# A change to a kernel

A Trainium2 kernel in raw Bass. Each change is traced through the code before it is run; then its result is given, and at the end why.

## The inputs

From the reference program:

~~~python
kernel_name = 'mk_seq_postln_d1_jaxref_r8_7c2ab9'
~~~

The reference program's inputs, by name, type and shape:

~~~text
L0_attn_x: float32 [8, 256, 256]
L0_attn_Wq: float32 [256, 256]
L0_attn_Wk: float32 [64, 256]
L0_attn_Wv: float32 [64, 256]
L0_attn_Wo: float32 [256, 256]
L0_ffn_gate_w: float32 [32, 256]
L0_ffn_w11: float32 [32, 128, 256]
L0_ffn_w33: float32 [32, 128, 256]
L0_ffn_w22: float32 [32, 256, 128]
L0_ffn_sw1: float32 [256, 256]
L0_ffn_sw2: float32 [256, 256]
L0_ffn_sw3: float32 [256, 256]
~~~

## The kernel

This version passes the check below. Parts that the changes do not touch are left out, as marked.

~~~python
from contextlib import ExitStack
import concourse.bass as bass
from concourse import mybir
F32 = mybir.dt.float32
F32R = mybir.dt.float32r
BF16 = mybir.dt.bfloat16
I32 = mybir.dt.int32
U32 = mybir.dt.uint32
ALU = mybir.AluOpType
ACT = mybir.ActivationFunctionType
AX = mybir.AxisListType
P = 128
BATCH, SEQ, DIM = 8, 256, 256
TOKENS = BATCH * SEQ
TILES = TOKENS // P
KC = DIM // P
HEADS, GROUPS, HD = 16, 4, 16
# ... lines 18 to 20 left out
EXPERTS, INTER = 32, 128
RGROUPS, TOPG, TOPK = 8, 4, 6
ROUTE_SCALE = 2.5
EPS = 1e-5
ROW = DIM + 2
REGION = TOKENS + P
SLOTS = TOKENS * TOPK // P + EXPERTS
# ... lines 28 to 34 stand in the diff
UNROLL = 8
C_ID, C_TRI, C_IOTA, C_REG, C_SLOT, C_END = 0, 128, 256, 288, 320, 321
def need(eng, semaphore, value):
    if not isinstance(value, int) or value > 0:
        eng.wait_ge(semaphore, value)
def need_apart(eng, semaphore, value, passed):
# ... lines 41 to 46 stand in the diff
        def sb(name, shape, dt=F32, where=ctx):
# ... lines 48 to 53 stand in the diff
        k_scratch = dram("k_scratch", [GROUPS, 4, HD, SEQ])
        routed = dram("routed", [EXPERTS * REGION + P, ROW])
        expert_out = dram("expert_out", [TOKENS * TOPK, DIM])
        x_sum = sb("x_sum", [P, TILES, DIM])
        x1T_all = sb("x1T_all", [P, KC, TOKENS])
        cst = sb("cst", [P, C_END])
        ident = cst[:, C_ID:C_ID + P]
# ... lines 61 to 64 left out
        wo_sb = sb("wo_sb", [P, GROUPS, DIM])
        gw_sb = sb("gw_sb", [P, KC, P])
        sw1_sb = sb("sw1_sb", [P, KC, DIM])
        sw3_sb = sb("sw3_sb", [P, KC, DIM])
        sw2_sb = sb("sw2_sb", [P, KC, DIM])
        attn_T = [sb(f"attn_T{i}", [P, GROUPS, SEQ]) for i in range(2)]
        resid = sb("resid", [P, 2, DIM])
        x1 = [sb(f"x1_{i}", [P, 2, DIM]) for i in range(2)]
        x1T = [sb(f"x1T_{i}", [P, KC, SEQ]) for i in range(2)]
        rows = sb("rows", [P, 2, TOPK, ROW])
        codes = sb("codes", [P, TILES, TOPK], I32)
        empty = sb("empty", [P, ROW])
        bn = sb("bn", [P, 2, 6])
        mv = sb("mv", [P, 2, 2])
        small = sb("small", [P, 8, 2])
# ... lines 80 to 105 left out
        before = sb("before", [P, EXPERTS])
# ... lines 107 to 109 left out
        slot_tab = sb("slot_tab", [1, 2, P], I32)
# ... lines 111 to 129 left out
        early.close()
        late = ctx
        out_t = out.rearrange("b s d -> (b s) d").rearrange("(t p) d -> t p d", p=P)
        w13_sb = sb("w13_sb", [P, EXPERTS, KC, 2 * INTER], F32, late)
        w2_sb = sb("w2_sb", [P, EXPERTS, DIM], F32, late)
# ... lines 135 to 148 stand in the diff
        late_loaded = sem("late_loaded")
        xt_loaded = [sem(f"xt_loaded{i}") for i in range(2)]
        xn_loaded = [sem(f"xn_loaded{i}") for i in range(2)]
        set_up = sem("set_up")
        pool_set_up = sem("pool_set_up")
        dve_passed, pool_passed, sp_passed = sem("dve_passed"), sem("pool_passed"), sem("sp_passed")
        q_projected, q_hi_ready, q_lo_ready = sem("q_projected"), sem("q_hi_ready"), sem("q_lo_ready")
        kv_projected, k_hi_ready, k_lo_ready = sem("kv_projected"), sem("k_hi_ready"), sem("k_lo_ready")
        v_copied = sem("v_copied")
        qk_stored = sem("qk_stored")
        qk_packed = [sem(f"qk_packed{i}") for i in range(2)]
        scores_ready, biased, probs_ready = sem("scores_ready"), sem("biased"), sem("probs_ready")
        pt_ready, pt_copied, pv_done = sem("pt_ready"), sem("pt_copied"), sem("pv_done")
        l_inv_ready, normed, wo_done = sem("l_inv_ready"), sem("normed"), sem("wo_done")
        ln_step, ln_root, x1_ready = sem("ln_step"), sem("ln_root"), sem("x1_ready")
        x1t_ready, x1t_copied, x1t_kept = sem("x1t_ready"), sem("x1t_copied"), sem("x1t_kept")
        logits_ready, gate_exp, gate_step, ranks_ready = (
            sem("logits_ready"), sem("gate_exp"), sem("gate_step"), sem("ranks_ready"))
        picks, first_copied = sem("picks"), sem("first_copied")
        rows_copied, scattered = sem("rows_copied"), sem("scattered")
        counts_ready, fin_step, slots_turned, tails_written = (
# ... lines 170 to 182 stand in the diff
            body(0, 0, 0, post=False, nxt=True)
            with eng.Fori(0, (BATCH - 2) // 2) as i:
                body(2 * i + 1, 1, i, post=True, nxt=True)
# ... lines 186 to 198 stand in the diff
            sp.dma_start(wk_sb[:], wk).then_inc(w_loaded, 16)
            sp.dma_start(wv_sb[:], wv).then_inc(w_loaded, 16)
            def load_xt(b, par):
                need(sp, kv_projected, b - 1)
                sp.dma_start(xt[par][:], xT[:, bass.ds(b * SEQ, SEQ)].rearrange("(c p) t -> p c t", p=P)
                             ).then_inc(xt_loaded[par], 16)
            def load_xn(b, par):
                need(sp, ln_step, LN_STEPS * (b - 2) + 1)
                sp.dma_start(xn[par][:], x[bass.ds(b * SEQ, SEQ), :].rearrange("(t p) d -> p t d", p=P)
                             ).then_inc(xn_loaded[par], 16)
            def pack(b, par, h):
                need_apart(sp, qk_packed[1 - par], 96 * (h + par), sp_passed)
# ... lines 211 to 224 left out
                src = q_scratch.rearrange("(i a) c d t -> a (c d) i t", a=2)
                for a in range(2):
                    for c1 in range(2):
                        r = 64 * a + 32 * c1
                        sp.dma_start(q_pack[par][r:r + 32].bitcast(F32), src[a]).then_inc(qk_packed[par], 16)
# ... lines 230 to 238 left out
            sp.dma_start(bias_sb[:], bias).then_inc(w_loaded, 16)
# ... lines 240 to 246 left out
            def keep_x1t(b, par):
                sp.wait_ge(x1t_copied, b + 1)
                sp.dma_start(x1T_all[:, :, bass.ds(b * SEQ, SEQ)], x1T[par][:]).then_inc(x1t_kept, 16)
            def body(b, par, h, post, nxt):
                if nxt:
                    if post:
                        load_xt(b + 1, 1 - par)
                    pack(b + 1, 1 - par, h + par)
                if post:
                    keep_x1t(b - 1, 1 - par)
                    if nxt:
                        load_xn(b + 1, 1 - par)
            attention_loop(sp, body)
            sp.wait_ge(ln_step, LN_STEPS * (BATCH - 1) + 1)
            sp.wait_ge(pv_done, 4 * BATCH)
            for c in range(4):
                e = slice(8 * c, 8 * c + 8)
                sp.dma_start(w13_sb[:, e], w13[:, e]).then_inc(late_loaded, 16)
            sp.dma_start(w2_sb[:], w2).then_inc(late_loaded, 16)
# ... lines 266 to 268 left out
            with sp.Fori(0, EXPERTS) as e:
                at = sp.value_load(tail_at[0:1, bass.ds(e, 1)], min_val=0, max_val=EXPERTS * REGION)
                sp.dma_start(routed[bass.ds(at, P), :], empty[:]).then_inc(tails_written, 16)
            sp.dma_start(routed[EXPERTS * REGION:EXPERTS * REGION + P, :], empty[:]).then_inc(tails_written, 16)
            sp.wait_ge(tails_written, 16 * (EXPERTS + 1))
            sp.wait_ge(scattered, 16 * 2 * TOPK * BATCH)
            sp.wait_ge(fin_step, 15)
# ... lines 276 to 311 stand in the diff
            def project_q(b, par, h):
                pe.wait_ge(xt_loaded[par], 16 * (h + 1))
                need(pe, q_lo_ready, b)
                need(pe, x1t_copied, b - 2)
                for m in range(2):
                    for c in range(KC):
                        last = pe.matmul(Q_BANK[:, SEQ * m:SEQ * m + SEQ], wq_sb[:, c, P * m:P * m + P],
                                         xt[par][:, c, :], start=(c == 0), stop=(c == KC - 1))
                last.then_inc(q_projected, 1)
            def project_kv(b, par):
                need(pe, picks, 2 * (b - 2))
                for c in range(KC):
                    pe.matmul(KV_BANK[0:GROUPS * HD, 0:SEQ], wk_sb[:, c, :], xt[par][:, c, :],
                              start=(c == 0), stop=(c == KC - 1))
                for t in range(2):
                    for c in range(KC):
                        last = pe.matmul(KV_BANK[:, SEQ + P * t:SEQ + P * t + P], xt[par][:, c, P * t:P * t + P],
                                         wv_sb[:, c, :], start=(c == 0), stop=(c == KC - 1))
                last.then_inc(kv_projected, 1)
# ... lines 331 to 339 left out
            def turn_probs(b, g, j):
# ... lines 341 to 345 left out
                if j < 2:
                    for r in (2 * j, 2 * j + 1):
                        for qb in range(2):
                            at = SEQ * (r % 2) + P * qb
                            last = pe.transpose(pb[:, at:at + P], probs[g % 2][qb][:, r, 0:P], ident)
                else:
                    for r in range(REP):
                        last = pe.transpose(pb[:, P * r:P * r + P], probs[g % 2][1][:, r, P:2 * P], ident)
                last.then_inc(pt_ready, 1)
            def values(b, par, g):
# ... lines 356 to 359 left out
                for bank_, lhs in ((O_BANK, v_sb[par]), (L_BANK, None)):
                    for kb, pT in ((0, pT0[g % 2]), (1, pT1[g % 2])):
                        for r in range(REP):
                            w = ones32[:] if lhs is None else lhs[:, kb, 32 * g:32 * g + 32]
                            last = pe.matmul(bank_[32 * r:32 * r + 32, P * kb:SEQ], w, pT[:, r, :],
                                             start=(kb == 0), stop=(kb == 1), skip_group_check=True)
                last.then_inc(pv_done, 1)
            def project_out(b, par):
                pe.wait_ge(normed, 4 * b + 4)
                pe.wait_ge(k_lo_ready, min(b + 3, BATCH) if isinstance(b, int) else b + 3)
                pe.wait_ge(v_copied, min(b + 3, BATCH) if isinstance(b, int) else b + 3)
                for t in range(2):
                    for g in range(GROUPS):
                        last = pe.matmul(KV_BANK[:, DIM * t:DIM * t + DIM], attn_T[par][:, g, P * t:P * t + P],
                                         wo_sb[:, g, :], start=(g == 0), stop=(g == GROUPS - 1))
                last.then_inc(wo_done, 1)
            def turn_x1(b, par):
                pe.wait_ge(x1_ready, 2 * b + 2)
                pe.wait_ge(q_lo_ready, min(b + 3, BATCH) if isinstance(b, int) else b + 3)
                for c in range(KC):
                    for t in range(2):
                        last = pe.transpose(Q_BANK[:, SEQ * c + P * t:SEQ * c + P * t + P],
                                            x1[par][:, t, P * c:P * c + P], ident)
                last.then_inc(x1t_ready, 1)
            def gate(b, par):
                pe.wait_ge(x1t_copied, b + 1)
                pe.wait_ge(ln_step, LN_STEPS * b + 1)
                for t in range(2):
                    for c in range(KC):
                        last = pe.matmul(KV_BANK[:, P * t:P * t + P], x1T[par][:, c, P * t:P * t + P],
                                         gw_sb[:, c, :], start=(c == 0), stop=(c == KC - 1))
                last.then_inc(logits_ready, 1)
            def ranks(b, par):
                pe.wait_ge(gate_step, GATE_STEPS * b + 22)
                for t in range(2):
                    at = KV_BANK[:, SEQ + EXPERTS * t:SEQ + EXPERTS * t + EXPERTS]
                    pe.matmul(at, tri[:], chosen[:, t, :], start=True, stop=False)
                    last = pe.matmul(at, ones_b[:], seen[par][t][:], start=False, stop=True)
                last.then_inc(ranks_ready, 1)
            def body(b, par, h, post, nxt):
                o = 1 - par
                for g in range(GROUPS):
                    for u in range(4):
                        if g < GROUPS - 1:
                            scores(b, par, h, g + 1, u)
                        elif nxt:
                            scores(b + 1, o, h + par, 0, u)
                        if u < 3:
                            turn_probs(b, g, u)
                        if g == 2 and u == 1 and post:
                            turn_x1(b - 1, o)
                    if g == 0:
                        if post:
                            values(b - 1, o, GROUPS - 1)
                        if nxt:
                            project_q(b + 1, o, h + par)
                            project_kv(b + 1, o)
                    if g == 1 and post:
                        project_out(b - 1, o)
                    if g == 2 and post:
                        gate(b - 1, o)
                    if g == 3 and post:
                        ranks(b - 1, o)
                    if g > 0:
                        values(b, par, g - 1)
# ... lines 425 to 436 left out
            pe.matmul(KV_BANK[:, 0:EXPERTS], ones_b[:], seen[0][0][:], start=True, stop=True).then_inc(counts_ready, 1)
            def shared(tb):
                n = 512
                for m in range(2):
                    need(pe, sh_act, 2 * tb - 1 + m)
                    for w, bk in ((sw1_sb, S_BANK[m]), (sw3_sb, T_BANK[m])):
                        for c in range(KC):
                            last = pe.matmul(bk[:], w[:, c, P * m:P * m + P], x1T_all[:, c, bass.ds(n * tb, n)],
                                             start=(c == 0), stop=(c == KC - 1))
                    last.then_inc(sh_up, 1)
                pe.wait_ge(sh_act, 2 * tb + 2)
                for t in range(4):
                    need(pe, sh_added, 4 * tb + t - 1)
                    for m in range(2):
                        last = pe.matmul((O_BANK, L_BANK)[t % 2][:, 0:DIM], sh_a[m][:, P * t:P * t + P],
                                         sw2_sb[:, m, :], start=(m == 0), stop=(m == 1))
                    last.then_inc(sh_down, 1)
            pe.wait_ge(x1t_kept, 16 * BATCH)
            shared(0)
            with pe.Fori(1, TOKENS // 512) as tb:
                shared(tb)
            pe.wait_ge(fin_step, 14)
            for k in range(2):
                last = pe.transpose(KV_BANK[0:1, P * k:P * k + P], fin[:, 6 + k:7 + k], ident)
            last.then_inc(slots_turned, 1)
# ... lines 462 to 506 stand in the diff
            def split_q(b):
                act.wait_ge(q_projected, b + 1)
                need(act, qk_stored, 128 * b)
                act.activation(q_hi[:].rearrange("p m t -> p (m t)"), Q_BANK[:], ACT.Copy, scale=QSCALE
                               ).then_inc(q_hi_ready, 1)
            def split_kv(b, par):
                act.wait_ge(kv_projected, b + 1)
                act.activation(k_hi[:], KV_BANK[0:GROUPS * HD, 0:SEQ], ACT.Copy).then_inc(k_hi_ready, 1)
                need(act, pv_done, 4 * (b - 1))
                act.activation(v_sb[par][:].rearrange("p t n -> p (t n)"), KV_BANK[:, SEQ:2 * SEQ], ACT.Copy
                               ).then_inc(v_copied, 1)
            def exps(b, g, u):
# ... lines 519 to 523 left out
                for r in range(2):
                    act.wait_ge(biased, 2 * unit + r + 1)
                    act.activation(probs[g % 2][qb][:, 2 * pair + r, :], s_neg[u][:, r, 0:n], ACT.Exp,
                                   bias=m_neg[:, u, r:r + 1], scale=-1.0).then_inc(probs_ready, 1)
# ... lines 528 to 537 left out
            def ln_first_root(b):
                act.wait_ge(ln_step, LN_STEPS * b + 6)
                act.activation(small[:, 1, :], small[:, 0, :], ACT.Ln).then_inc(ln_root, 1)
                act.wait_ge(ln_root, 2 * b + 1)
                act.activation(small[:, 2, :], small[:, 1, :], ACT.Exp, scale=-0.5).then_inc(ln_root, 1)
# ... lines 543 to 547 left out
            def gate_exps(b):
                act.wait_ge(logits_ready, b + 1)
                act.activation(e_neg[:], KV_BANK[:, 0:SEQ].rearrange("p (t e) -> p t e", e=P)[:, :, 0:EXPERTS],
                               ACT.Exp, scale=-1.0).then_inc(gate_exp, 1)
            def body(b, par, h, post, nxt):
                o = 1 - par
                for g in range(GROUPS):
                    if g == 2 and post:
                        ln_first_root(b - 1)
                    for u in range(4):
                        if g < GROUPS - 1:
                            exps(b, g + 1, u)
                        elif nxt:
                            exps(b + 1, 0, u)
                        if u < 3:
                            copy_pt(b, g, u)
                        if g == 2 and u == 1 and post:
                            copy_x1t(b - 1, o)
                    if g == 0 and nxt:
                        split_q(b + 1)
                        split_kv(b + 1, o)
                    if g == 2 and post:
                        gate_exps(b - 1)
# ... lines 571 to 574 left out
            attention_loop(act, body)
# ... lines 576 to 578 left out
            def shared(tb):
                for m in range(2):
                    act.wait_ge(sh_up, 2 * tb + m + 1)
                    need(act, sh_act, 2 * tb + m - 1)
                    act.activation(sh_g[m][:], S_BANK[m][:], ACT.Silu).then_inc(sh_silu, 1)
# ... lines 584 to 619 stand in the diff
            dve.memset(ones_b[:], 1.0).then_inc(set_up, 1)
            dve.memset(seen[0][0][:], 0.0).then_inc(set_up, 1)
            dve.memset(one_row[:], 1.0).then_inc(set_up, 1)
            for i in range(2):
                dve.memset(k_pack[i][P // 2:P, :, 0, :].bitcast(F32), 0.0).then_inc(set_up, 1)
# ... lines 625 to 627 left out
            def split_q(b):
                dve.wait_ge(q_hi_ready, b + 1)
                need(dve, qk_stored, 128 * b)
                dve.scalar_tensor_tensor(q_lo[:].rearrange("p m t -> p (m t)"), Q_BANK[:], QSCALE,
                                         q_hi[:].rearrange("p m t -> p (m t)").bitcast(F32),
                                         ALU.mult, ALU.subtract).then_inc(q_lo_ready, 1)
# ... lines 634 to 638 left out
            def bias_max(b, g, u):
# ... lines 640 to 644 left out
                for r in range(2):
                    dve.tensor_tensor_reduce(
                        out=s_neg[u][:, r, 0:n], in0=S_BANK[qb][:, n * r:n * r + n],
                        in1=bias_sb[:, REP * g + 2 * pair + r, SEQ - n:SEQ], scale=-1.0, scalar=BIG,
                        op0=ALU.add, op1=ALU.min, accum_out=m_neg[:, u, r:r + 1]).then_inc(biased, 1)
            def norm(b, par, g):
# ... lines 651 to 654 left out
                dve.reciprocal(l_inv[:], L_BANK[:, 0:SEQ]).then_inc(l_inv_ready, 1)
                dve.wait_ge(l_inv_ready, 4 * b + g + 1)
                dve.tensor_tensor(attn_T[par][:, g, :], O_BANK[:, 0:SEQ], l_inv[:], ALU.mult).then_inc(normed, 1)
            def ln_stats(b, par, h):
                n = LN_STEPS * b
# ... lines 660 to 662 left out
                dve.tensor_tensor(resid[:].rearrange("p t d -> p (t d)"), KV_BANK[:],
                                  xn[par][:].rearrange("p t d -> p (t d)"), ALU.add).then_inc(ln_step, 1)
                dve.wait_ge(ln_step, n + 1)
                for t in range(2):
                    dve.bn_stats(bn[:, t, :], resid[:, t, :]).then_inc(ln_step, 1)
                need_apart(dve, ln_step, n + 3, dve_passed)
                for t in range(2):
# ... lines 670 to 677 stand in the diff
                dve.wait_ge(semaphore, n + 2)
                dve.tensor_scalar(d, c, -0.5, 1.5, ALU.mult, ALU.add).then_inc(semaphore, 1)
                dve.wait_ge(semaphore, n + 3)
                dve.tensor_tensor(r, y, d, ALU.mult).then_inc(semaphore, 1)
# ... lines 682 to 688 stand in the diff
                    dve.tensor_scalar(x1[par][:, t, :], resid[:, t, :], mv[:, t, 0:1], small[:, 6, t:t + 1],
                                      ALU.subtract, ALU.mult).then_inc(x1_ready, 1)
            def router(b, par, part):
                n = GATE_STEPS * b
                done = [0]
# ... lines 694 to 696 left out
                def after(k):
                    need_apart(dve, gate_step, n + k, dve_passed)
                iota8 = iota[:, 0:RGROUPS]
                if part == 0:
                    dve.wait_ge(gate_exp, b + 1)
                    need(dve, gate_step, n)
                    op(1, dve.tensor_scalar(e_one[:], e_neg[:], 1.0, None, ALU.add))
# ... lines 704 to 768 left out
            def body(b, par, h, post, nxt):
                o = 1 - par
                for g in range(GROUPS):
                    if g == 2 and post:
                        ln_stats(b - 1, o, h - 1 + par)
                    for u in range(4):
                        if g < GROUPS - 1:
                            bias_max(b, g + 1, u)
                        elif nxt:
                            bias_max(b + 1, 0, u)
                        if g == 2 and u == 0 and post:
                            ln_apply(b - 1, o)
                        if g == 3 and u < 3 and post:
                            router(b - 1, o, u)
                    if g == 0:
                        if post:
                            norm(b - 1, o, GROUPS - 1)
                        if nxt:
                            split_q(b + 1)
                            split_k(b + 1)
                    if g > 0:
                        norm(b, par, g - 1)
                    if g == 3 and post:
                        router(b - 1, o, 3)
# ... lines 793 to 805 left out
            slot = cst[:, C_SLOT:C_SLOT + 1]
# ... lines 807 to 823 left out
            for k, f in enumerate(steps):
                need(dve, fin_step, k)
                f().then_inc(fin_step, 1)
            def shared(tb):
                for m in range(2):
                    dve.wait_ge(sh_silu, 2 * tb + m + 1)
                    need(dve, sh_down, 4 * tb)
                    dve.tensor_tensor(sh_a[m][:], T_BANK[m][:], sh_g[m][:], ALU.mult).then_inc(sh_act, 1)
                for t in range(4):
                    tile = x_sum[:, bass.ds(4 * tb + t, 1), :].rearrange("p a d -> p (a d)")
                    dve.wait_ge(sh_down, 4 * tb + t + 1)
                    dve.tensor_tensor(tile, (O_BANK, L_BANK)[t % 2][:, 0:DIM], tile, ALU.add).then_inc(sh_added, 1)
            dve.wait_ge(rows_copied, 4 * BATCH)
            shared(0)
            with dve.Fori(1, TOKENS // 512) as tb:
# ... lines 839 to 883 stand in the diff
            pool.memset(empty[:, DIM:DIM + 1].bitcast(I32), NO_ROW).then_inc(pool_set_up, 1)
            pool.memset(empty[:, DIM + 1:ROW], 0.0).then_inc(pool_set_up, 1)
            pool.iota(codes[:], [[P * TOPK, TILES], [1, TOPK]], base=0, channel_multiplier=TOPK
                      ).then_inc(pool_set_up, 1)
            def dispatch(b, par):
                need_apart(pool, x1_ready, 2 * b + 2, pool_passed)
                need_apart(pool, scattered, 16 * 2 * TOPK * b, pool_passed)
                pool.tensor_copy(x_sum[:, bass.ds(2 * b, 2), :], x1[par][:]).then_inc(rows_copied, 1)
                for t in range(2):
                    ins = pool.tensor_copy(rows[:, t, :, 0:DIM],
                                           x1[par][:, t, :].unsqueeze(1).to_broadcast([P, TOPK, DIM]))
# ... lines 895 to 898 left out
                pool.tensor_copy(rows[:, :, :, DIM:DIM + 1].bitcast(I32),
                                 codes[:, bass.ds(2 * b, 2), :].unsqueeze(3)).then_inc(rows_copied, 1)
                need_apart(pool, gate_step, GATE_STEPS * b + 18, pool_passed)
                pool.tensor_copy(rows[:, :, :, DIM + 1:ROW], weight[:].unsqueeze(3)).then_inc(rows_copied, 1)
                need_apart(pool, gate_step, GATE_STEPS * b + GATE_STEPS, pool_passed)
                need_apart(pool, rows_copied, 4 * b + 4, pool_passed)
                need_apart(pool, first_copied, b + 1, pool_passed)
                for t in range(2):
                    for j in range(TOPK):
                        pool.indirect_dma_start(
                            routed, bass.IndirectOffsetOnAxis(ap=position[:, t, j:j + 1], axis=0),
                            rows[:, t, j, :], None).then_inc(scattered, 16)
            pool.wait_ge(pool_set_up, 4)
            dispatch(0, 0)
            with pool.Fori(0, (BATCH - 2) // 2) as i:
# ... lines 914 to 928 stand in the diff
    c = np.zeros((P, C_END), np.float32)
    c[:, C_ID:C_ID + P] = np.eye(P)
    c[:, C_TRI:C_TRI + P] = np.triu(np.ones((P, P)), 1)
    c[:, C_IOTA:C_IOTA + EXPERTS] = np.arange(EXPERTS)
    c[:, C_REG:C_REG + EXPERTS] = np.arange(EXPERTS) * REGION
# ... lines 934 to 937 left out
    bias = -slopes[None, :, None] * root[:, None, :]
    return c, np.where(dist[:, None, :] >= 0, bias, np.float32(-1e30)).astype(np.float32)
def kernel(L0_attn_x, L0_attn_Wq, L0_attn_Wk, L0_attn_Wv, L0_attn_Wo, L0_ffn_gate_w,
# ... lines 941 to 954 left out
    consts, bias = _constants()
# ... lines 956 to 971 left out
~~~

## The check

Each version is built for the chip and then run in the instruction-level simulator with its race detector on. The run must end, and the outputs must be finite and agree with the reference within bounds. A version can fail by a data race, a semaphore race, a deadlock, NaN or inf, wrong values, a read of memory that it has not written, or a refusal by the build. The simulator fills memory that was never written with NaN and refuses most reads of bytes that still belong to an earlier tile.

## Change 1, to the kernel above

~~~diff
--- before.py
+++ after.py
@@ -28,7 +28,7 @@
 NO_ROW = 1 << 20
 LN_STEPS = 10
 GATE_STEPS = 24
-F_STEPS = 9
+F_STATS = 7
 W_LOADED = 16 * 10
 SET_UP = 9
 BIG = 3.0e38
@@ -41,6 +41,22 @@
     need(eng, semaphore, value)
     if not isinstance(value, int):
         eng.sem_inc(passed, 1)
+class Turn:
+    def __init__(self, eng, turn, slot=None):
+        keep = (lambda v: v) if isinstance(turn, int) else eng.snap
+        self.turn, self.slot = turn, slot
+        self.first = isinstance(turn, int) and turn == 0
+        self.counts = {-1: turn, 0: keep(turn + 1), 1: keep(turn + 2)}
+        self.counts16 = {d: keep(16 * self.counts[d]) for d in (-1, 0, 1)}
+    def exists(self, k, ahead):
+        at = self.slot if self.slot is not None else (k if self.first else UNROLL + k)
+        return 0 <= at + ahead < SLOTS
+    def wait(self, eng, semaphores, k, ahead, by=1, again=0):
+        at = k + ahead
+        d = at // UNROLL + again
+        if d < -1:
+            raise ValueError("not held in a register")
+        need(eng, semaphores[at % UNROLL], (self.counts16 if by == 16 else self.counts)[d])
 def build(nc, xT, x, wq, wk, wv, wo, bias, consts, gate_w, w13, w2, sw1, sw3, sw2, out):
     ctx, early = ExitStack(), ExitStack()
     with ctx:
@@ -48,6 +64,8 @@
             return where.enter_context(nc.sbuf_tensor(name, shape, dt))
         def sem(name):
             return ctx.enter_context(nc.semaphore(name))
+        def sems(name):
+            return [sem(f"{name}{k}") for k in range(UNROLL)]
         def dram(name, shape, dt=F32):
             return nc.dram_tensor(name, shape, dt, kind="Internal").ap()
         q_scratch = dram("q_scratch", [HEADS, 2, HD, SEQ])
@@ -135,14 +153,18 @@
         sh_g = [sb(f"sh_g{m}", [P, 512], F32, late) for m in range(2)]
         sh_a = [sb(f"sh_a{m}", [P, 512], F32, late) for m in range(2)]
         xg = [sb(f"xg{i}", [P, ROW], F32, late) for i in range(UNROLL)]
-        xgT = [sb(f"xgT{i}", [P, KC, P], F32, late) for i in range(2)]
-        eg = [sb(f"eg{i}", [P, INTER], F32, late) for i in range(2)]
+        xgT = [sb(f"xgT{i}", [P, KC, P], F32, late) for i in range(4)]
+        eg = [sb(f"eg{i}", [P, INTER], F32, late) for i in range(4)]
         ea = [sb(f"ea{i}", [P, INTER], F32, late) for i in range(2)]
         eaT = [sb(f"eaT{i}", [P, INTER], F32, late) for i in range(2)]
-        rows_y = [x1T_all[:, i, 0:TOPK * DIM] for i in range(2)]
-        y_sum = attn_T[1][:, 0, :]
-        f_out = [attn_T[0][:, i, :] for i in range(2)]
-        ey = [sb(f"ey{i}", [P, DIM], F32, late) for i in range(4)]
+        rows_y = [w13_sb[:, 3 * i:3 * i + 3].rearrange("p e c n -> p (e c n)") for i in range(4)]
+        f_out = w2_sb[:, 0:4].rearrange("p (k t) d -> p k t d", k=2)
+        f_resid = w2_sb[:, 4:6]
+        y_sum = w2_sb[:, 6, :]
+        f_bn = sb("f_bn", [P, 2, 2, 6])
+        f_mv = sb("f_mv", [P, 2, 2, 2])
+        f_small = sb("f_small", [P, 2, 8, 2])
+        ey = [rows[:, k // 4, k % 4, 0:DIM] for k in range(UNROLL)]
         bank = [ctx.enter_context(nc.psum_tensor(f"bank{i}", [P, 512], F32)) for i in range(8)]
         S_BANK, T_BANK, O_BANK, L_BANK, KV_BANK, Q_BANK = bank[0:2], bank[2:4], bank[4], bank[5], bank[6], bank[7]
         w_loaded = sem("w_loaded")
@@ -170,13 +192,13 @@
             sem("counts_ready"), sem("fin_step"), sem("slots_turned"), sem("tails_written"))
         sh_up, sh_silu, sh_act, sh_down, sh_added = (
             sem("sh_up"), sem("sh_silu"), sem("sh_act"), sem("sh_down"), sem("sh_added"))
-        xg_loaded = [sem(f"xg_loaded{i}") for i in range(UNROLL)]
-        xg_turned, xg_copied = sem("xg_turned"), sem("xg_copied")
-        gu_ready, e_silu, e_act = sem("gu_ready"), sem("e_silu"), sem("e_act")
-        ea_turned, ea_copied, e_down, ey_ready = sem("ea_turned"), sem("ea_copied"), sem("e_down"), sem("ey_ready")
-        ey_sent = [sem(f"ey_sent{i}") for i in range(4)]
-        yc_loaded = [sem(f"yc_loaded{i}") for i in range(2)]
-        f_step, f_root, f_done = sem("f_step"), sem("f_root"), sem("f_done")
+        xg_loaded, xg_turned, xg_copied = sems("xg_loaded"), sems("xg_turned"), sems("xg_copied")
+        gu_ready, e_silu, e_act = sems("gu_ready"), sems("e_silu"), sems("e_act")
+        ea_turned, ea_copied, e_down = sems("ea_turned"), sems("ea_copied"), sems("e_down")
+        ey_ready, ey_sent = sems("ey_ready"), sems("ey_sent")
+        y_loaded = [sem(f"y_loaded{i}") for i in range(4)]
+        f_summed, f_stat, f_root, f_fin, f_half, f_done = (
+            sem("f_summed"), sem("f_stat"), sem("f_root"), sem("f_fin"), sem("f_half"), sem("f_done"))
         out_stored = [sem(f"out_stored{i}") for i in range(2)]
         block = ctx.enter_context(nc.Block())
         def attention_loop(eng, body):
@@ -186,13 +208,20 @@
                 body(2 * i + 2, 0, i + 1, post=True, nxt=True)
             body(BATCH - 1, 1, (BATCH - 1) // 2, post=True, nxt=False)
         def slot_loop(eng, step):
-            for s in range(UNROLL):
-                step(s, s, 0)
+            for k in range(UNROLL):
+                step(k, Turn(eng, 0))
             with eng.Fori(1, SLOTS // UNROLL - 1) as i:
+                turn = Turn(eng, i)
                 for k in range(UNROLL):
-                    step(UNROLL * i + k, k, i)
+                    step(k, turn)
             for s in range(SLOTS - UNROLL, SLOTS + 2):
-                step(s, s % UNROLL, s // UNROLL)
+                step(s % UNROLL, Turn(eng, s // UNROLL, s))
+        def pair_loop(eng, body):
+            body(0, 0, 0)
+            with eng.Fori(0, (TILES // 2 - 2) // 2) as i:
+                body(2 * i + 1, 1, i)
+                body(2 * i + 2, 0, i + 1)
+            body(TILES // 2 - 1, 1, TILES // 4 - 1)
         @block.sync
         def _(sp):
             sp.dma_start(wq_sb[:], wq).then_inc(w_loaded, 16)
@@ -276,36 +305,45 @@
             def load_slot(s, k, turn):
                 at = sp.value_load(slot_tab[0:1, 0, bass.ds(s, 1)], min_val=0, max_val=EXPERTS * REGION)
                 if turn is not None:
-                    sp.wait_ge(ey_sent[k % 4], 16 * (turn * (UNROLL // 4) + k // 4 - 1))
+                    sp.wait_ge(ey_sent[k], turn)
                 sp.dma_start(xg[k][:], routed[bass.ds(at, P), :]).then_inc(xg_loaded[k], 16)
             sp.wait_ge(sh_added, 16)
             for k in range(UNROLL):
                 load_slot(k, k, None)
             with sp.Fori(1, SLOTS // UNROLL) as i:
+                sent = sp.snap(16 * i)
                 for k in range(UNROLL):
-                    load_slot(UNROLL * i + k, k, i)
-            for k in range(4):
-                sp.wait_ge(ey_sent[k], 16 * SLOTS // 4)
+                    load_slot(UNROLL * i + k, k, sent)
+            for k in range(UNROLL):
+                sp.wait_ge(ey_sent[k], 16 * SLOTS // UNROLL)
             y_view = expert_out.rearrange("(t p j) d -> t p (j d)", p=P, j=TOPK)
-            def load_y(t, k, again):
-                if again:
-                    sp.wait_ge(f_step, F_STEPS * (t - 2) + 1)
-                sp.dma_start(rows_y[k], y_view[bass.ds(t, 1)].rearrange("a p n -> (a p) n")
-                             ).then_inc(yc_loaded[k], 16)
-            def store(t, k):
-                sp.wait_ge(f_done, t + 1)
-                sp.dma_start(out_t[bass.ds(t, 1)].rearrange("a p d -> (a p) d"), f_out[k]
-                             ).then_inc(out_stored[k], 16)
+            def load_y(p, par, again=True):
+                for t in range(2):
+                    if again:
+                        if t == 0:
+                            sp.wait_ge(f_stat, F_STATS * (p - 2) + 1)
+                        else:
+                            sp.wait_ge(f_summed, p - 1)
+                    sp.dma_start(rows_y[2 * par + t], y_view[bass.ds(2 * p + t, 1)].rearrange("a p n -> (a p) n")
+                                 ).then_inc(y_loaded[2 * par + t], 16)
+            def store(p, par):
+                sp.wait_ge(f_half, p + 1)
+                sp.wait_ge(f_done, p + 1)
+                sp.dma_start(out_t[bass.ds(2 * p, 2)].rearrange("t p d -> p t d"), f_out[:, par]
+                             ).then_inc(out_stored[par], 16)
             load_y(0, 0, False)
             load_y(1, 1, False)
-            with sp.Fori(0, TILES // 2 - 1) as i:
-                for k in range(2):
-                    store(2 * i + k, k)
-                    load_y(2 * i + k + 2, k, True)
+            load_y(2, 0)
+            with sp.Fori(0, TILES // 4 - 2) as i:
+                load_y(2 * i + 3, 1)
+                store(2 * i, 0)
+                load_y(2 * i + 4, 0)
+                store(2 * i + 1, 1)
+            load_y(TILES // 2 - 1, 1)
+            for p in range(TILES // 2 - 4, TILES // 2):
+                store(p, p % 2)
             for k in range(2):
-                store(TILES - 2 + k, k)
-            for k in range(2):
-                sp.wait_ge(out_stored[k], 16 * TILES // 2)
+                sp.wait_ge(out_stored[k], 16 * TILES // 4)
         @block.tensor
         def _(pe):
             pe.wait_ge(w_loaded, W_LOADED)
@@ -462,45 +500,64 @@
             pe.wait_ge(fin_step, 15)
             pe.wait_ge(late_loaded, 16 * 5)
             pe.wait_ge(sh_added, TILES)
-            def turn_rows(s, k, turn):
-                pe.wait_ge(xg_loaded[k], 16 * (turn + 1))
-                need(pe, xg_copied, s - 1)
-                bk = (KV_BANK, Q_BANK)[k % 2]
+            def turn_rows(k, turn, ahead):
+                at = (k + ahead) % UNROLL
+                turn.wait(pe, xg_loaded, k, ahead, 16)
                 for c in range(KC):
-                    last = pe.transpose(bk[:, P * c:P * c + P], xg[k][:, P * c:P * c + P], ident)
-                last.then_inc(xg_turned, 1)
-            def gate_up(s, k):
-                e = pe.value_load(slot_tab[0:1, 1, bass.ds(s, 1)], min_val=0, max_val=EXPERTS - 1)
-                pe.wait_ge(xg_copied, s + 1)
-                need(pe, e_act, s - 1)
+                    last = pe.transpose((KV_BANK, Q_BANK)[at % 2][:, P * c:P * c + P],
+                                        xg[at][:, P * c:P * c + P], ident)
+                last.then_inc(xg_turned[at], 1)
+            def gate_up(k, turn, e):
+                turn.wait(pe, xg_copied, k, 0)
                 for c in range(KC):
-                    last = pe.matmul(S_BANK[k % 2][:, 0:2 * INTER], xgT[k % 2][:, c, :],
+                    last = pe.matmul(S_BANK[k % 2][:, 0:2 * INTER], xgT[k % 4][:, c, :],
                                      w13_sb[:, bass.ds(e, 1), c, :].rearrange("p a n -> p (a n)"),
                                      start=(c == 0), stop=(c == KC - 1))
-                last.then_inc(gu_ready, 1)
-                return e
-            def turn_act(s, k):
-                pe.wait_ge(e_act, s + 1)
-                need(pe, ea_copied, s - 1)
-                pe.transpose(T_BANK[k % 2][:, 0:P], ea[k % 2][:], ident).then_inc(ea_turned, 1)
-            def down(s, k, e=None):
-                e = pe.value_load(slot_tab[0:1, 1, bass.ds(s, 1)], min_val=0, max_val=EXPERTS - 1)
-                pe.wait_ge(ea_copied, s + 1)
-                need(pe, ey_ready, s - 1)
-                pe.matmul((O_BANK, L_BANK)[k % 2][:, 0:DIM], eaT[k % 2][:],
+                last.then_inc(gu_ready[k], 1)
+            def turn_act(k, turn):
+                at = (k - 1) % UNROLL
+                turn.wait(pe, e_act, k, -1)
+                pe.transpose(T_BANK[at % 2][:, 0:P], ea[at % 2][:], ident).then_inc(ea_turned[at], 1)
+            def down(k, turn, e):
+                at = (k - 2) % UNROLL
+                turn.wait(pe, ea_copied, k, -2)
+                if not turn.exists(k, 0):
+                    turn.wait(pe, ey_ready, k, -4)
+                pe.matmul((O_BANK, L_BANK)[at % 2][:, 0:DIM], eaT[at % 2][:],
                           w2_sb[:, bass.ds(e, 1), :].rearrange("p a n -> p (a n)"),
-                          start=True, stop=True).then_inc(e_down, 1)
-            def step(s, k, turn):
-                if not isinstance(s, int) or s < SLOTS:
-                    gate_up(s, k)
-                if not isinstance(s, int) or s + 1 < SLOTS:
-                    turn_rows(s + 1, (k + 1) % UNROLL, turn + (k + 1) // UNROLL)
-                if not isinstance(s, int) or s >= 2:
-                    down(s - 2, (k - 2) % UNROLL)
-                if not isinstance(s, int) or 1 <= s <= SLOTS:
-                    turn_act(s - 1, (k - 1) % UNROLL)
-            turn_rows(0, 0, 0)
+                          start=True, stop=True).then_inc(e_down[at], 1)
+            def expert_of(slot):
+                return pe.value_load(slot_tab[0:1, 1, bass.ds(slot, 1)], min_val=0, max_val=EXPERTS - 1)
+            experts = {}
+            def step(k, turn):
+                slot = UNROLL * turn.turn + k
+                if k == 0 and turn.exists(k, 0):
+                    experts.clear()
+                if turn.exists(k, 0):
+                    experts[k] = expert_of(slot)
+                    gate_up(k, turn, experts[k])
+                if turn.exists(k, 2):
+                    turn_rows(k, turn, 2)
+                if turn.exists(k, -2):
+                    if k < 2:
+                        e = expert_of(slot - 2)
+                    else:
+                        e = experts[k - 2]
+                    down(k, turn, e)
+                if turn.exists(k, -1):
+                    turn_act(k, turn)
+            for k in range(2):
+                turn_rows(k, Turn(pe, 0), 0)
             slot_loop(pe, step)
+            def final(p, par, h):
+                pe.wait_ge(y_loaded[2 * par + 1], 16 * (h + 1))
+                need(pe, f_done, p - 1)
+                tile = x_sum[:, bass.ds(2 * p + 1, 1), :].rearrange("p a d -> p (a d)")
+                for j in range(TOPK + 1):
+                    src = rows_y[2 * par + 1][:, DIM * j:DIM * j + DIM] if j < TOPK else tile
+                    last = pe.matmul(S_BANK[par][:, 0:DIM], ident, src, start=(j == 0), stop=(j == TOPK))
+                last.then_inc(f_summed, 1)
+            pair_loop(pe, final)
         @block.scalar
         def _(act):
             act.preload_act_table_set("natural_log_exp_and_others")
@@ -584,36 +641,48 @@
             shared(0)
             with act.Fori(1, TOKENS // 512) as tb:
                 shared(tb)
-            def step(s, k, turn):
-                loop = not isinstance(s, int)
-                if loop or s < SLOTS:
-                    act.wait_ge(gu_ready, s + 1)
-                    need(act, e_act, s - 1)
-                    act.activation(eg[k % 2][:], S_BANK[k % 2][:, 0:INTER], ACT.Silu).then_inc(e_silu, 1)
-                if loop or s + 1 < SLOTS:
-                    act.wait_ge(xg_turned, s + 2)
-                    need(act, gu_ready, s)
-                    act.activation(xgT[(k + 1) % 2][:].rearrange("p c t -> p (c t)"),
-                                   (KV_BANK, Q_BANK)[(k + 1) % 2][:, 0:DIM], ACT.Copy).then_inc(xg_copied, 1)
-                if loop or s >= 2:
-                    k2 = (k - 2) % UNROLL
-                    act.wait_ge(e_down, s - 1)
-                    turn2 = turn if k >= 2 else turn - 1
-                    need(act, ey_sent[k2 % 4], 16 * (2 * turn2 + k2 // 4))
-                    act.activation(ey[k2 % 4][:], (O_BANK, L_BANK)[k2 % 2][:, 0:DIM], ACT.Copy,
-                                   scale=xg[k2][:, DIM + 1:DIM + 2]).then_inc(ey_ready, 1)
-            act.wait_ge(xg_turned, 1)
-            act.activation(xgT[0][:].rearrange("p c t -> p (c t)"), KV_BANK[:, 0:DIM], ACT.Copy
-                           ).then_inc(xg_copied, 1)
+            def copy_rows(k, turn, ahead):
+                at = (k + ahead) % UNROLL
+                turn.wait(act, xg_turned, k, ahead)
+                act.activation(xgT[at % 4][:].rearrange("p c t -> p (c t)"),
+                               (KV_BANK, Q_BANK)[at % 2][:, 0:DIM], ACT.Copy).then_inc(xg_copied[at], 1)
+            def step(k, turn):
+                if k >= UNROLL - 2 and turn.exists(k, 0):
+                    turn.wait(act, ey_sent, k, 0, 16, again=-1)
+                if turn.exists(k, 0):
+                    turn.wait(act, gu_ready, k, 0)
+                    act.activation(eg[k % 4][:], S_BANK[k % 2][:, 0:INTER], ACT.Silu).then_inc(e_silu[k], 1)
+                if turn.exists(k, -2):
+                    at = (k - 2) % UNROLL
+                    turn.wait(act, e_down, k, -2)
+                    if k >= 2:
+                        turn.wait(act, ey_sent, k, -2, 16, again=-1)
+                    act.activation(ey[at], (O_BANK, L_BANK)[at % 2][:, 0:DIM], ACT.Copy,
+                                   scale=xg[at][:, DIM + 1:DIM + 2]).then_inc(ey_ready[at], 1)
+                if turn.exists(k, 2):
+                    copy_rows(k, turn, 2)
+            for k in range(2):
+                copy_rows(k, Turn(act, 0), 0)
             slot_loop(act, step)
-            def final_root(t):
-                act.wait_ge(f_step, F_STEPS * t + 5)
-                act.activation(small[:, 1, 0:1], small[:, 0, 0:1], ACT.Ln).then_inc(f_root, 1)
-                act.wait_ge(f_root, 2 * t + 1)
-                act.activation(small[:, 2, 0:1], small[:, 1, 0:1], ACT.Exp, scale=-0.5).then_inc(f_root, 1)
+            def final_apply(p, par, h):
+                act.wait_ge(f_fin, 5 * p + 5)
+                need(act, out_stored[par], 16 * h)
+                for t, src in enumerate((f_resid[:, par, :], S_BANK[par][:, 0:DIM])):
+                    last = act.activation(f_out[:, par, t, :], src, ACT.Identity, scale=f_small[:, par, 6, t:t + 1],
+                                          bias=f_small[:, par, 7, t:t + 1])
+                    if t == 0:
+                        last.then_inc(f_half, 1)
+                last.then_inc(f_done, 1)
+            def final(p, par, h):
+                act.wait_ge(f_stat, F_STATS * p + F_STATS)
+                act.activation(f_small[:, par, 1, :], f_small[:, par, 0, :], ACT.Ln).then_inc(f_root, 1)
+                act.wait_ge(f_root, 2 * p + 1)
+                act.activation(f_small[:, par, 2, :], f_small[:, par, 1, :], ACT.Exp, scale=-0.5).then_inc(f_root, 1)
+                if not isinstance(p, int) or p > 0:
+                    final_apply(p - 1, 1 - par, h - 1 + par)
             act.preload_act_table_set("natural_log_exp_and_others")
-            with act.Fori(0, TILES) as t:
-                final_root(t)
+            pair_loop(act, final)
+            final_apply(TILES // 2 - 1, 1, TILES // 4 - 1)
         @block.vector
         def _(dve):
             dve.memset(ones32[:], 1.0).then_inc(set_up, 1)
@@ -670,8 +739,8 @@
                     dve.bn_aggr(mv[:, t, :], bn[:, t, :]).then_inc(ln_step, 1)
                 dve.wait_ge(ln_step, n + 5)
                 dve.tensor_scalar(small[:, 0, :], mv[:, :, 1], EPS, None, ALU.add).then_inc(ln_step, 1)
-            def polish(semaphore, n, w):
-                v, y, a, c, d, r = (small[:, k, 0:w] for k in (0, 2, 3, 4, 5, 6))
+            def polish(semaphore, n, cols, w):
+                v, y, a, c, d, r = (cols[:, k, 0:w] for k in (0, 2, 3, 4, 5, 6))
                 dve.tensor_tensor(a, y, y, ALU.mult).then_inc(semaphore, 1)
                 dve.wait_ge(semaphore, n + 1)
                 dve.tensor_tensor(c, a, v, ALU.mult).then_inc(semaphore, 1)
@@ -682,7 +751,7 @@
                 dve.wait_ge(semaphore, n + 4)
             def ln_apply(b, par):
                 dve.wait_ge(ln_root, 2 * b + 2)
-                polish(ln_step, LN_STEPS * b + 6, 2)
+                polish(ln_step, LN_STEPS * b + 6, small, 2)
                 need(dve, x1t_ready, b)
                 need(dve, rows_copied, 4 * b)
                 for t in range(2):
@@ -839,45 +908,44 @@
                 shared(tb)
             dve.wait_ge(slots_turned, 1)
             dve.tensor_copy(slot_tab[0:1].rearrange("a k s -> a (k s)"), KV_BANK[0:1, 0:2 * P]).then_inc(fin_step, 1)
-            def step(s, k, turn):
-                loop = not isinstance(s, int)
-                if loop or s < SLOTS:
-                    dve.wait_ge(e_silu, s + 1)
-                    need(dve, ea_turned, s - 1)
-                    dve.tensor_tensor(ea[k % 2][:], S_BANK[k % 2][:, INTER:2 * INTER], eg[k % 2][:], ALU.mult
-                                      ).then_inc(e_act, 1)
-                if loop or 1 <= s <= SLOTS:
-                    k1 = (k - 1) % 2
-                    dve.wait_ge(ea_turned, s)
-                    need(dve, e_down, s - 2)
-                    dve.tensor_copy(eaT[k1][:], T_BANK[k1][:, 0:P]).then_inc(ea_copied, 1)
+            def step(k, turn):
+                if turn.exists(k, 0):
+                    turn.wait(dve, e_silu, k, 0)
+                    dve.tensor_tensor(ea[k % 2][:], S_BANK[k % 2][:, INTER:2 * INTER], eg[k % 4][:], ALU.mult
+                                      ).then_inc(e_act[k], 1)
+                if turn.exists(k, -1):
+                    at = (k - 1) % UNROLL
+                    turn.wait(dve, ea_turned, k, -1)
+                    dve.tensor_copy(eaT[at % 2][:], T_BANK[at % 2][:, 0:P]).then_inc(ea_copied[at], 1)
             slot_loop(dve, step)
-            def final(t, k, h):
-                n = F_STEPS * t
-                dve.wait_ge(yc_loaded[k], 16 * (h + 1))
-                need(dve, f_done, t)
-                need(dve, f_step, n)
-                dve.tensor_reduce(y_sum, rows_y[k].rearrange("p (j d) -> p d j", j=TOPK), AX.X, ALU.add
-                                  ).then_inc(f_step, 1)
-                dve.wait_ge(f_step, n + 1)
-                dve.tensor_tensor(resid[:, 0, :], y_sum, x_sum[:, bass.ds(t, 1), :].rearrange("p a d -> p (a d)"),
-                                  ALU.add).then_inc(f_step, 1)
-                dve.wait_ge(f_step, n + 2)
-                dve.bn_stats(bn[:, 0, :], resid[:, 0, :]).then_inc(f_step, 1)
-                need_apart(dve, f_step, n + 3, dve_passed)
-                dve.bn_aggr(mv[:, 0, :], bn[:, 0, :]).then_inc(f_step, 1)
-                dve.wait_ge(f_step, n + 4)
-                dve.tensor_scalar(small[:, 0, 0:1], mv[:, 0, 1:2], EPS, None, ALU.add).then_inc(f_step, 1)
-                dve.wait_ge(f_root, 2 * t + 2)
-                polish(f_step, n + 5, 1)
-                need(dve, out_stored[k], 16 * h)
-                dve.tensor_scalar(f_out[k], resid[:, 0, :], mv[:, 0, 0:1], small[:, 6, 0:1],
-                                  ALU.subtract, ALU.mult).then_inc(f_done, 1)
-            final(0, 0, 0)
-            final(1, 1, 0)
-            with dve.Fori(1, TILES // 2) as h:
-                for k in range(2):
-                    final(2 * h + k, k, h)
+            def final_stage2(p, par):
+                dve.wait_ge(f_root, 2 * p + 2)
+                polish(f_fin, 5 * p, f_small[:, par], 2)
+                dve.scalar_tensor_tensor(f_small[:, par, 7, :], f_mv[:, par, :, 0], -1.0, f_small[:, par, 6, :],
+                                         ALU.mult, ALU.mult).then_inc(f_fin, 1)
+            def final(p, par, h):
+                n = F_STATS * p
+                tile = x_sum[:, bass.ds(2 * p, 1), :].rearrange("p a d -> p (a d)")
+                dve.wait_ge(y_loaded[2 * par], 16 * (h + 1))
+                need(dve, f_stat, n)
+                dve.tensor_reduce(y_sum, rows_y[2 * par].rearrange("p (j d) -> p d j", j=TOPK), AX.X, ALU.add
+                                  ).then_inc(f_stat, 1)
+                dve.wait_ge(f_stat, n + 1)
+                need(dve, f_done, p - 1)
+                dve.tensor_tensor(f_resid[:, par, :], y_sum, tile, ALU.add).then_inc(f_stat, 1)
+                dve.wait_ge(f_summed, p + 1)
+                dve.bn_stats(f_bn[:, par, 1, :], S_BANK[par][:, 0:DIM]).then_inc(f_stat, 1)
+                dve.wait_ge(f_stat, n + 2)
+                dve.bn_stats(f_bn[:, par, 0, :], f_resid[:, par, :]).then_inc(f_stat, 1)
+                need_apart(dve, f_stat, n + 4, dve_passed)
+                for t in range(2):
+                    dve.bn_aggr(f_mv[:, par, t, :], f_bn[:, par, t, :]).then_inc(f_stat, 1)
+                dve.wait_ge(f_stat, n + 6)
+                dve.tensor_scalar(f_small[:, par, 0, :], f_mv[:, par, :, 1], EPS, None, ALU.add).then_inc(f_stat, 1)
+                if not isinstance(p, int) or p > 0:
+                    final_stage2(p - 1, 1 - par)
+            pair_loop(dve, final)
+            final_stage2(TILES // 2 - 1, 1)
         @block.gpsimd
         def _(pool):
             pool.memset(empty[:, 0:DIM], 0.0).then_inc(pool_set_up, 1)
@@ -914,15 +982,16 @@
                 dispatch(2 * i + 1, 1)
                 dispatch(2 * i + 2, 0)
             dispatch(BATCH - 1, 1)
-            def send(s, k):
-                need_apart(pool, ey_ready, s + 1, pool_passed)
+            def send(k, count):
+                need_apart(pool, ey_ready[k], count, pool_passed)
                 pool.indirect_dma_start(
                     expert_out, bass.IndirectOffsetOnAxis(ap=xg[k][:, DIM:DIM + 1].bitcast(I32), axis=0),
-                    ey[k % 4][:], None, bounds_check=TOKENS * TOPK - 1, oob_is_err=False
-                ).then_inc(ey_sent[k % 4], 16)
+                    ey[k], None, bounds_check=TOKENS * TOPK - 1, oob_is_err=False
+                ).then_inc(ey_sent[k], 16)
             with pool.Fori(0, SLOTS // UNROLL) as i:
+                count = pool.snap(i + 1)
                 for k in range(UNROLL):
-                    send(UNROLL * i + k, k)
+                    send(k, count)
 _OUT = (BATCH, SEQ, DIM)
 def _constants():
     import numpy as np
~~~

### Trace

1. The hunks, in the diff's order.
- Constants: `F_STEPS = 9` becomes `F_STATS = 7`.
- New class `Turn`: per-turn wait values for semaphores kept one per slot residue.
- New `sems()` helper, giving 8 semaphores per name.
- Buffers: `xgT` and `eg` go from 2 to 4. `ey` becomes 8 views of `rows`. `rows_y` becomes 4 views of `w13_sb`; `f_out`, `f_resid` and `y_sum` become views of `w2_sb`. `f_bn`, `f_mv` and `f_small` are new.
- Semaphores: 11 slot groups of 8, 4 `y_loaded`, 6 `f_*`.
- `slot_loop` is rewritten and `pair_loop` is new.
- SP: `load_slot`, `load_y` and `store`. PE: slot step plus `final` on `S_BANK`. ACT: slot step, `final` and `final_apply`. DVE: `polish` arguments, slot step, `final` and `final_stage2`. Pool: `send`.

2. Loop arithmetic. SLOTS = 2048·6/128 + 32 = 128, so there are 16 turns of 8. `slot_loop` runs turn 0 unrolled, turns 1..14 in `Fori(1, 15)`, then s = 120..129 with turn 15 or 16. Residue k holds count turn+1 after its slot. `counts[d]` = turn+1+d: at k=6, ahead 2, at=8 gives d=1 and turn+2 on residue 0, which is slot 8(turn+1). At s=128, ahead −4 gives residue 4, d=−1, value 16, which is slot 124. These agree.

3. Can `turn_rows(k+2)` overwrite KV/Q before slot k is copied? It follows `gate_up(k)`, which waits `xg_copied` for slot k; the bank is shared by k and k+2. Closed. For slots 0 and 1, `pe.wait_ge(fin_step, 15)` covers DVE's read of `KV_BANK`.

4. `S_BANK[k%2]` in `gate_up(k)`: slot k−2 was read by ACT's Silu and DVE's multiply. `turn_act` in step k−1 waited `e_act` of slot k−2, and DVE waits `e_silu` first. Closed. `T_BANK` for slot k−1: slot k−3's copy was awaited by `down` one step earlier (`ea_copied`).

5. The removed `need(pe, ey_ready, s - 1)`: what orders `down` of slot k−2 behind ACT's read of O/L for slot k−4? ACT step k−2 issues the `ey` copy of slot k−4 and then `copy_rows` of slot k. `gate_up(k)` waits that `xg_copied`, and ACT is strict FIFO by the Trainium skill's PSUM page. At s=128 and 129 no `gate_up` exists, and exactly there `if not turn.exists(k, 0)` adds the `ey_ready` wait. Closed.

6. Rotating SBUF. `xgT[a%4]` was last read by `gate_up(a-4)`; ACT waits `xg_turned` of a, issued after `gate_up(a-2)`, and matmuls complete in order. `eg`: ACT's `gu_ready` of k follows PE's wait on `e_act` k−2, past k−4. `ea[k%2]`: DVE waited `ea_turned` k−2 in step k−1. `eaT` for slot k−1: `ea_turned` k−1 comes after `down(k-2)` on PE, hence after `down(k-3)`. All close.

7. `ey[k]` in `rows`: are the scatter DMAs finished? SP waits `scattered` for 16·2·6·8 before loading slots; ACT's first write follows `e_down`, PE and `xg_loaded`. On reuse, k≥2 waits `ey_sent[k-2]` ≥ 16·turn. Residues 6 and 7 are written at steps 0 and 1 of the next turn, and steps 6 and 7 wait 16·turn beforehand. The prior send in turn i−1 brings 16·i. Closed. The last writes, at s=128 and 129, were covered by s=126 and 127.

8. `xg[k]` reload waits `ey_sent[k]` ≥ 16·i. That send follows the `ey` activation, which read the weight column, and the transpose. No cycle: slot 8(i+1) needs the send of slot 8i, produced at step 2, and PE wants it at step 6. Only one DMA per residue is in flight, so 16-step counts are unambiguous. At the end SP waits 256 on each of 8.

9. Experts. `experts` is cleared at k=0; k≥2 uses `experts[k-2]` from the same turn, while k<2 reloads `slot-2`. At s=128 that is 126. Good.

10. New aliases. `rows_y[i]` has 3·2·256 = 1536 = TOPK·DIM columns. Their loads follow all eight `ey_sent` waits, so every `gate_up` and `down` has read its weights. `y_sum`, `f_resid` and `f_out` are first written after `y_loaded`, hence equally late. SBUF: +2048 +1024 +256 −4096 bytes, so it shrinks. Printed semaphores come to roughly 153 of the 256 on the core, of which some are reserved.

11. Pairs. 8 pairs: 0, then 1..6 for i=0..2, then 7 with h=3. `f_stat` increments seven times: reduce, add, two `bn_stats`, two `bn_aggr`, scalar. `f_fin` increments four in `polish` plus one, so 5p+5. Both match.

12. Pair hazards. PE rewrites `S_BANK[par]` after `f_done` ≥ p−1, i.e. after apply of p−2, itself behind `bn_stats`. `f_resid` has the same wait. `y_sum` waits `f_stat` n. `f_small` rows 6 and 7: `f_root` 2p+2 comes after ACT's `final_apply(p-2)` in queue order. Row 0: DVE's stage 2 of p−2 waited its roots. `f_out` waits `out_stored` 16h; for p=2, par 0, the nested h−1+par gives 0 for pair 1. `load_y` for t=0 waits the reduce, for t=1 `f_summed`, each the sole reader. ACT and DVE on `S_BANK[par]` are ordered through `f_fin`.

13. Deadlock? SP order is load 0,1,2 then load3, store0, load4, store1, load5, store2, load6, store3, load7, stores 4..7. Store0 needs `final_apply(0)`, in ACT's pair 1. Load4 needs the pair 2 reduce and sum; sum 2 needs `f_done` 1, already possible. DVE pair 7 needs apply 5, which needs store3, after load6, which needs the pair 4 reduce and sum. No cycle. Final counts are 4 stores each, 64.

14. Operands and values. ACT computes rstd·x + (−mean·rstd), with bias from `scalar_tensor_tensor`; the skill's ScalarE page allows per-partition scale and bias. The PE sum is seven identity matmuls, start at j=0 and stop at j=6, 256 columns in one bank. PE reads `x_sum` after `sh_added` = 16. `bn_stats` takes one PSUM input. The store puts `f_out[:, par]`, shape P×2×256, onto tiles 2p and 2p+1.

15. Forecast: the riskiest access is `down` overwriting O/L without a direct wait, closed by `turn.wait(pe, xg_copied, k, 0)` and the tail wait. No fault remains; register pressure from `snap` and held experts cannot be settled from the lines. A pass is expected.

Verdict before the run: it passes the check (chance of passing: 82 in 100).

### Result

The version passed the check.

## Why change 1 passed

A near version failed with a data race:

~~~text
PsumBankConflict: PSUM bank conflict (core 0): PE WRITE(bank5) and the earlier Activation READ(bank5) both use PSUM bank 5, partitions 0-31, and nothing orders them: the earlier instruction is Activation instruction #798 and engine PE is only synchronized with Activation instructions through #797.
Prior Instruction I-4088 : ACT Activation wait:S[ey_sent5]>=240 out=[dt.float32@rows_set+1806:[[3096, 128], [1, 256]]] in=[dt.float32@bank5_set:[[512, 128], [1, 256]], 0, dt.float32@xg5_set+257:[[258, 128], [1, 1]], 0] func=ActivationFunctionType.Copy  update:S[ey_ready5]++1
[cut]
~~~

From that version to this one:

~~~diff
--- before.py
+++ after.py
@@ -522,4 +522,6 @@
                 at = (k - 2) % UNROLL
                 turn.wait(pe, ea_copied, k, -2)
+                if not turn.exists(k, 0):
+                    turn.wait(pe, ey_ready, k, -4)
                 pe.matmul((O_BANK, L_BANK)[at % 2][:, 0:DIM], eaT[at % 2][:],
                           w2_sb[:, bass.ds(e, 1), :].rearrange("p a n -> p (a n)"),
~~~

The place most likely to break is PE overwriting `O_BANK` or `L_BANK` in `down` while ACT still reads the slot two earlier. The old `need(pe, ey_ready, s - 1)` is gone. In the steady turns, ACT issues the `ey` copy of slot k-4 and then `copy_rows` of slot k. `gate_up(k)` waits for that `xg_copied`, and the skill's PSUM page makes ACT strict FIFO, so the read is done before `down` writes.

At s=128 and s=129 no `gate_up` runs. The near version lacks only the tail wait. Its message shows ACT reading bank5 into `rows_set+1806`, with `ey_sent5` at 240 and `ey_ready5` raised: slot 125, issued at s=127. The conflicting PE write is then `down` of slot 127 at s=129. PE knew ACT only through #797, by the printed order the Silu of slot 127, one short of #798. At s=128 the chain `ea_copied` of 126, DVE's earlier wait on `e_silu` of 127, ACT FIFO already covers slot 124.

The rule, from the message and the PSUM page: two engines on one bank and quadrant need an ordering. In the passing version `turn.wait(pe, ey_ready, k, -4)` asks residue 5 for 16, which is slot 125.

The trace in hindsight. The forecast was right. Step 5 decided it: it found the ordering through `xg_copied` and the tail wait at s=128 and 129. The near run sharpens step 5: of the two tail steps, s=129 is the exposed one. Step 15 left register pressure from `snap` and held experts open; the pass settles that for the build and simulator, and nothing about the chip. Step 3 leaned on left-out lines for the earlier `fin_step` increments.

To carry over. When a direct wait on a PSUM reader is replaced by an order carried through another instruction of that reader's engine, check the drain steps of the loop, where the carrying instruction is no longer issued.
